# A change to a kernel

A Trainium2 kernel in Tile for eight cores. Each change is traced through the code before it is run; then its result is given, and at the end why.

## The inputs

From the reference program:

~~~python
kernel_name = 'mk_decoder_postln_d1_seqx_r4_3c2bed'
~~~

The reference program's inputs, by name, type and shape, before any split over the cores:

~~~text
x: bfloat16 [1, 2048, 256]
ctx_1024: bfloat16 [1, 1601, 256]
L0_attn_W_in: bfloat16 [256, 256]
L0_attn_b_in: bfloat16 [256]
L0_attn_log_A: bfloat16 [16, 16]
L0_attn_B_p: bfloat16 [16, 16]
L0_attn_C_p: bfloat16 [16, 16]
L0_attn_W_out: bfloat16 [256, 256]
L0_attn_b_out: bfloat16 [256]
L0_attn_gamma: bfloat16 [256]
L0_attn_beta: bfloat16 [256]
L0_xattn_Wq: bfloat16 [256, 512]
L0_xattn_Wk: bfloat16 [256, 512]
L0_xattn_Wv: bfloat16 [256, 512]
L0_xattn_Wo: bfloat16 [512, 256]
L0_xattn_bo: bfloat16 [256]
L0_ffn_router_w: bfloat16 [16, 256]
L0_ffn_gate_up_proj: bfloat16 [16, 256, 512]
L0_ffn_down_proj: bfloat16 [16, 256, 256]
L0_ffn_shared_gate_w: bfloat16 [1024, 256]
L0_ffn_shared_up_w: bfloat16 [1024, 256]
L0_ffn_shared_down_w: bfloat16 [256, 1024]
~~~

## The kernel

This version passes the check below.

~~~python
import numpy as np
from concourse import mybir
import concourse.bass as bass
from concourse import masks
F32 = mybir.dt.float32
BF = mybir.dt.bfloat16
FR = mybir.dt.float32r
I32 = mybir.dt.int32
F16 = mybir.dt.float16
A = mybir.ActivationFunctionType
OP = mybir.AluOpType
AX = mybir.AxisListType
EPS = 1e-5
W = 32
NX = 7
NW = 16 + NX
NS = NW * W
CH = 7
KB = 705
def input_shard_spec():
    return {
        "x": (None, ("core_a", "core_b", "hbm"), None),
        "L0_xattn_Wk": (None, ("core_a", "core_b")),
        "L0_xattn_Wv": (None, ("core_a", "core_b")),
    }
def _table():
    p = np.arange(128)
    e = np.arange(16.0)
    t = {}
    t["U"] = (p[:, None] < p[None, :]).astype(np.float32)
    t["pri"] = np.tile(16.0 - e, (128, 2))
    t["thr"] = np.tile(np.repeat(W * np.arange(1, NX + 1), 16), (128, 1))
    j = np.arange(NX)[:, None]
    t["jid"] = np.tile((j + 15 - e[None, :15]).reshape(-1), (128, 1))
    t["jwt"] = np.tile(np.broadcast_to(16.0 ** (j % 4), (NX, 15)).reshape(-1), (128, 1))
    t["sid"] = p[:, None] + 128.0 * np.arange(6)[None, :]
    off, cols = {}, 0
    for n, v in t.items():
        off[n] = (cols, v.shape[1])
        cols += v.shape[1]
    return np.ascontiguousarray(np.concatenate(list(t.values()), 1).astype(np.float32)), off
def kernel(tc, ins, outs):
    nc = tc.nc
    ALL = [list(range(8))]
    blob_np, off = _table()
    blob_d = nc.inline_tensor(blob_np, name="tbl_const")
    iota_d = nc.inline_tensor(np.tile(np.arange(NS), (128, 1)).astype(np.float16), name="tbl_iota")
    rt_np = np.zeros((8, 128, 9), np.float32)
    for r in range(8):
        if r:
            rt_np[r, :, r - 1] = 1.0
        rt_np[r, :, 8] = 1.0 if r % 2 == 0 else (np.arange(128) >= 63)
    rt_d = nc.inline_tensor(rt_np, name="tbl_rank")
    from contextlib import ExitStack
    es = ExitStack()
    sb = es.enter_context(tc.sbuf_pool(name="sb", bufs=1))
    wk = es.enter_context(tc.sbuf_pool(name="wk", bufs=2))
    ps = es.enter_context(tc.psum_pool(name="ps", bufs=1))
    def S(name="S"):
        return ps.tile([128, 1024], F32, name=name, tag="S", bufs=2)
    def M(dt=F32, name="M"):
        return ps.tile([128, 512 if dt == F32 else 1024], dt, name=name, tag="M", bufs=4)
    def after(inst, dep):
        tc.add_manual_dep(inst.ins, dep.ins.name, mybir.DependencyInfo(mybir.DependencyClass.Sync, mybir.DependencyReason.DATA), reason="order of loads")
    w2 = lambda n: ins[n][:, :].rearrange("(c p) d -> p c d", p=128)
    ms = es.enter_context(tc.manual_schedule())
    def order(inst, dep):
        tc.add_manual_dep(inst.ins, dep.ins.name, mybir.DependencyInfo(mybir.DependencyClass.NoSync, mybir.DependencyReason.DATA), reason="order")
    def tr(out, in_, ident):
        nc.tensor.transpose(out, in_, ident)
    x_sb = sb.tile([128, 2, 256], BF, name="x_sb")
    win = sb.tile([128, 2, 256], BF, name="win")
    ctx = sb.tile([128, CH, 256], BF, name="ctx", tag="tA")
    rt = sb.tile([128, 9], F32, name="rt")
    rmask = rt[:, 0:8]
    bin_r = sb.tile([1, 256], BF, name="bin_r")
    cols = sb.tile([128, 3, 2], BF, name="cols")
    colv = lambda n: ins[n][:, :].flatten().rearrange("(c p) -> p c", p=128)
    wkk = sb.tile([128, 2, 128], BF, name="wkk")
    wv = sb.tile([128, 2, 128], BF, name="wv")
    wout = sb.tile([128, 2, 256], BF, name="wout")
    bout_r = sb.tile([1, 256], BF, name="bout_r")
    bcast = sb.tile([128, 2, 256], BF, name="bcast")
    wqb = sb.tile([128, 2, 512], BF, name="wqb")
    wob = sb.tile([128, 4, 256], BF, name="wob")
    nc.scalar.dma_start(out=x_sb[:], in_=ins["x"][0].rearrange("(c p) d -> p c d", p=128))
    nc.scalar.dma_start(out=win[:], in_=w2("L0_attn_W_in"))
    nc.scalar.dma_start(out=cols[:, 0, :], in_=colv("L0_attn_log_A"))
    nc.scalar.dma_start(out=cols[:, 1, :], in_=colv("L0_attn_B_p"))
    nc.sync.dma_start(out=bin_r[:], in_=ins["L0_attn_b_in"][:].unsqueeze(0))
    pid = nc.sync.partition_id()
    nc.sync.dma_start(out=ctx[:], in_=ins["ctx_1024"][0][bass.ds((pid % 2) * KB, CH * 128)].rearrange("(j p) d -> p j d", p=128))
    nc.sync.dma_start(out=wout[:], in_=w2("L0_attn_W_out"))
    nc.sync.dma_start(out=wkk[:], in_=w2("L0_xattn_Wk"))
    nc.sync.dma_start(out=wqb[:], in_=w2("L0_xattn_Wq"))
    nc.sync.dma_start(out=wv[:], in_=w2("L0_xattn_Wv"))
    nc.sync.dma_start(out=rt[:], in_=rt_d[bass.ds(pid, 1), :, :].rearrange("o p j -> (o p) j"))
    fall = sb.tile([128, 8, 2], F32, name="fall")
    kall = sb.tile([128, 8, CH * 128], BF, name="kall")
    vall = sb.tile([128, 8, CH, 130], BF, name="vall")
    idb = sb.tile([128, 128], BF, name="idb")
    idf = sb.tile([128, 128], F32, name="idf")
    vmine = sb.tile([128, CH, 2, 65], BF, name="vmine")
    masks.make_identity(nc, idb[:])
    cc_ctx = tc.collective(replica_groups=ALL, shared_outs=[fall[:], kall[:], vall[:]], sems=3)
    cc = cc_ctx.__enter__()
    sem_f, sem_k, sem_v = cc.sems
    nc.gpsimd.dma_start(out=cols[:, 2, :], in_=colv("L0_attn_C_p"))
    nc.gpsimd.dma_start(out=bout_r[:], in_=ins["L0_attn_b_out"][:].unsqueeze(0))
    for i, n in ((1, "L0_attn_beta"), (0, "L0_attn_gamma")):
        nc.gpsimd.dma_start(out=bcast[:, i, :], in_=ins[n][:].partition_broadcast(128))
    nc.gpsimd.memset(vmine[:, :, :, 64:65], 1.0)
    nc.gpsimd.tensor_copy(idf[:], idb[:])
    ones_b = sb.tile([128, 256], BF, name="ones_b")
    nc.vector.memset(ones_b[:], 1.0)
    ones_f = sb.tile([128, 16], F32, name="ones_f")
    nc.vector.memset(ones_f[:], 1.0)
    zero_f = sb.tile([128, 1], F32, name="zero_f")
    nc.vector.memset(zero_f[:], 0.0)
    nhalf = sb.tile([128, 1], F32, name="nhalf")
    nc.vector.memset(nhalf[:], -0.5)
    mean_b = sb.tile([128, 1], BF, name="mean_b")
    nc.vector.memset(mean_b[:], 1.0 / 256)
    ones_r = sb.tile([1, 128], FR, name="ones_r")
    nc.vector.tensor_copy(ones_r[:], ones_b[0:1, 0:128])
    a = sb.tile([128, 2], F32, name="a")
    nc.scalar.activation(a[:], cols[:, 0, :], A.Exp)
    nc.vector.tensor_scalar(a[:], a[:], 1.0, None, OP.add)
    nc.vector.reciprocal(a[:], a[:])
    def warm(n):
        p = M(name="warm")
        for i in range(n):
            nc.tensor.matmul(p[:, 0:256], ones_b[:, 0:128], ones_b[:], start=True, stop=True)
    warm(8)
    xT = sb.tile([128, 2, 256], BF, name="xT")
    winT = sb.tile([128, 2, 256], BF, name="winT")
    for src, dst, eng in ((x_sb, xT, nc.vector.tensor_copy), (win, winT, nc.scalar.copy)):
        p = M(BF)
        for k in range(2):
            for c in range(2):
                tr(p[:, k * 256 + c * 128:k * 256 + c * 128 + 128], src[:, c, k * 128:k * 128 + 128], idb[:])
        eng(dst[:].rearrange("p a b -> p (a b)"), p[:, 0:512])
    warm(3)
    sloc = sb.tile([128, 2, 256], F32, name="sloc", tag="tF")
    fin = sb.tile([128, 2], F32, name="fin")
    for ec in range(2):
        ph = M()
        o = ph[:, 0:256]
        nc.tensor.matmul(o, bin_r[:, ec * 128:ec * 128 + 128], ones_b[0:1, :], start=True, stop=False)
        for k in range(2):
            nc.tensor.matmul(o, winT[:, k, ec * 128:ec * 128 + 128], xT[:, k, :], start=False, stop=(k == 1))
        nc.vector.tensor_tensor_scan(sloc[:, ec, :], a[:, ec:ec + 1].to_broadcast([128, 256]), o, 0.0, OP.mult, OP.add)
    nc.vector.tensor_copy(fin[:], sloc[:, :, 255])
    inc = cc.remote_dma_broadcast_einops(fall[:], fin[:], remote_sem=sem_f, repeat="R p f -> S p R f")
    cc.wait_inc(sem_f, inc, acquire=[fall[:]])
    woT = sb.tile([128, 2, 256], FR, name="woT")
    pw_ = M(BF, name="pw")
    pm = M(name="pm")
    for ec in range(2):
        for c in range(2):
            tr(pw_[:, ec * 256 + c * 128:ec * 256 + c * 128 + 128], wout[:, c, ec * 128:ec * 128 + 128], idb[:])
        for c in range(2):
            nc.tensor.matmul(pm[:, ec:ec + 1], wout[:, c, ec * 128:ec * 128 + 128], mean_b[:], start=(c == 0), stop=(c == 1))
    bc = sb.tile([128, 2], F32, name="bc")
    nb = sb.tile([128, 2], F32, name="nb")
    nc.vector.tensor_tensor(bc[:], cols[:, 1, :], cols[:, 2, :], OP.mult)
    nc.vector.scalar_tensor_tensor(nb[:], pm[:, 0:2], -1.0, bc[:], OP.mult, OP.mult)
    for ec in range(2):
        nc.scalar.activation(woT[:, ec, :], pw_[:, ec * 256:ec * 256 + 256], A.Identity, scale=bc[:, ec:ec + 1], bias=nb[:, ec:ec + 1])
    bmean = sb.tile([1, 1], F32, name="bmean")
    bj = sb.tile([1, 256], F32, name="bj")
    boc = sb.tile([1, 256], FR, name="boc")
    nc.scalar.activation(bj[:], bout_r[:], A.Copy, scale=-1.0 / 256, accum_out=bmean[:])
    nc.scalar.activation(boc[:], bout_r[:], A.Identity, bias=bmean[:])
    apw = sb.tile([128, 2, 256], F32, name="apw", tag="tH")
    for ec in range(2):
        nc.vector.tensor_tensor_scan(apw[:, ec, :], a[:, ec:ec + 1].to_broadcast([128, 256]), zero_f[:].to_broadcast([128, 256]), 1.0, OP.mult, OP.add)
    ctxT = sb.tile([128, 2, CH * 128], BF, name="ctxT", tag="tB")
    for k in range(2):
        p = M(BF)
        for j in range(CH):
            tr(p[:, j * 128:j * 128 + 128], ctx[:, j, k * 128:k * 128 + 128], idb[:])
        nc.scalar.copy(ctxT[:, k, :], p[:, 0:CH * 128])
    kmine = sb.tile([128, CH * 128], BF, name="kmine")
    for o_, n in ((0, 512), (512, 384)):
        p = M()
        for k in range(2):
            nc.tensor.matmul(p[:, 0:n], wkk[:, k, :], ctxT[:, k, o_:o_ + n], start=(k == 0), stop=(k == 1))
        nc.scalar.copy(kmine[:, o_:o_ + n], p[:, 0:n])
    inc = cc.remote_dma_broadcast_einops(kall[:], kmine[:], remote_sem=sem_k, repeat="R p f -> S p R f")
    cc.wait_inc(sem_k, inc, acquire=[kall[:]])
    cs = sb.tile([128, 2, 8], F32, name="cs")
    cj = sb.tile([128, 2, 8], F32, name="cj")
    carry = sb.tile([128, 2], F32, name="carry")
    for ec in range(2):
        nc.vector.tensor_tensor_scan(cs[:, ec, :], apw[:, ec, 255:256].to_broadcast([128, 8]), fall[:, :, ec], 0.0, OP.mult, OP.add)
    for ec in range(2):
        nc.vector.scalar_tensor_tensor(cj[:, ec, :], cs[:, ec, :], 1.0, rmask, OP.mult, OP.mult, accum_out=carry[:, ec:ec + 1])
    st = sb.tile([128, 2, 256], FR, name="st")
    x1 = sb.tile([128, 2, 256], F32, name="x1", tag="tG")
    x1T = sb.tile([128, 2, 256], FR, name="x1T")
    qT = sb.tile([128, 4, 256], FR, name="qT")
    xb = sb.tile([128, 2, 256], F32, name="xb", tag="tE")
    wq = sb.tile([128, 2, 512], FR, name="wq", tag="tC")
    for c in range(2):
        nc.gpsimd.tensor_tensor(xb[:, c, :], x_sb[:, c, :], bcast[:, 1, :], OP.add)
    nc.gpsimd.tensor_copy(wq[:], wqb[:])
    def layernorm(srcs, dsts):
        stt = wk.tile([128, 2, 6], F32, name="stt")
        mv = wk.tile([128, 2, 2], F32, name="mv")
        rs = wk.tile([128, 2], F32, name="rs")
        for c in range(2):
            nc.vector.bn_stats(stt[:, c, :], srcs[c])
            nc.vector.bn_aggr(mv[:, c, :], stt[:, c, :])
            nc.vector.tensor_scalar(rs[:, c:c + 1], mv[:, c, 1:2], EPS, None, OP.add)
            nc.gpsimd.tensor_tensor(rs[:, c:c + 1], rs[:, c:c + 1], nhalf[:], OP.pow)
        for c in range(2):
            nc.vector.tensor_scalar(dsts[c], srcs[c], mv[:, c, 0:1], rs[:, c:c + 1], OP.subtract, OP.mult)
    CS = [(c, slice(c * 128, c * 128 + 128)) for c in range(2)]
    for c, sl in CS:
        for ec in range(2):
            nc.vector.scalar_tensor_tensor(st[:, ec, sl], apw[:, ec, sl], carry[:, ec:ec + 1], sloc[:, ec, sl], OP.mult, OP.add)
    os_, ss = [], wk.tile([128, 2], F32, name="ss")
    r1s = [wk.tile([128, 256], F32, name="r1") for c in range(2)]
    for c, sl in CS:
        po = M()
        o = po[:, 0:256]
        os_.append(o)
        nc.tensor.matmul(o, ones_r[:], boc[:], start=True, stop=False)
        for ec in range(2):
            nc.tensor.matmul(o, st[:, ec, sl], woT[:, ec, :], start=False, stop=(ec == 1))
    for c, sl in CS:
        sq = wk.tile([128, 256], F32, name="sq")
        nc.scalar.activation(sq[:], os_[c], A.Square, accum_out=ss[:, c:c + 1])
        nc.vector.tensor_scalar(ss[:, c:c + 1], ss[:, c:c + 1], 1.0 / 256, EPS, OP.mult, OP.add)
        nc.gpsimd.tensor_tensor(ss[:, c:c + 1], ss[:, c:c + 1], nhalf[:], OP.pow)
    for j0, nj in ((0, 4), (4, 3)):
        p = M()
        for i in range(nj):
            j = j0 + i
            for k in range(2):
                nc.tensor.matmul(p[:, i * 128:i * 128 + 128], ctxT[:, k, j * 128:j * 128 + 128], wv[:, k, :], start=(k == 0), stop=(k == 1))
        pvw = p[:].rearrange("p (j h d) -> p j h d", j=4, h=2)
        if j0 == 0:
            nc.scalar.copy(vmine[:, 0, :, 0:64], pvw[:, 0])
            nc.scalar.mul(vmine[:, 1, :, 0:64], pvw[:, 1], rt[:, 8:9])
            nc.scalar.copy(vmine[:, 2:4, :, 0:64], pvw[:, 2:4])
        else:
            nc.scalar.copy(vmine[:, 4:7, :, 0:64], pvw[:, 0:3])
    nc.gpsimd.tensor_copy(vmine[:, 1, :, 64], rt[:, 8:9].to_broadcast([128, 2]))
    inc = cc.remote_dma_broadcast_einops(vall[:], vmine[:].rearrange("p j h d -> p j (h d)"), remote_sem=sem_v, repeat="R p j f -> S p R j f")
    cc.wait_inc(sem_v, inc, acquire=[vall[:]])
    cc_ctx.__exit__(None, None, None)
    for c, sl in CS:
        nc.vector.scalar_tensor_tensor(r1s[c][:], os_[c], ss[:, c:c + 1], bcast[:, 0, :], OP.mult, OP.mult)
        nc.vector.tensor_tensor(r1s[c][:], r1s[c][:], xb[:, c, :], OP.add)
    layernorm([r[:] for r in r1s], [x1[:, c, :] for c in range(2)])
    for c, sl in CS:
        p = M()
        for k in range(2):
            tr(p[:, k * 128:k * 128 + 128], x1[:, c, k * 128:k * 128 + 128], idf[:])
        nc.scalar.copy(x1T[:, :, sl], p[:, 0:256].rearrange("p (k t) -> p k t", k=2))
    def queries(hp):
        p = M()
        for k in range(2):
            nc.tensor.matmul(p[:, 0:256], wq[:, k, hp * 128:hp * 128 + 128], x1T[:, k, :], start=(k == 0), stop=(k == 1))
        nc.vector.tensor_scalar(qT[:, hp, :], p[:, 0:256], 0.125, None, OP.mult)
    wo = sb.tile([128, 4, 256], FR, name="wo")
    blob = sb.tile([128, blob_np.shape[1]], F32, name="blob")
    iota = sb.tile([128, NS], F16, name="iota")
    rw = sb.tile([16, 256], BF, name="rw")
    bo_b = sb.tile([1, 256], BF, name="bo_b")
    bo_r = sb.tile([1, 256], FR, name="bo_r")
    idr = sb.tile([128, 128], FR, name="idr")
    onr = sb.tile([128, 128], FR, name="onr")
    neg_f = sb.tile([128, 16], F32, name="neg_f")
    hTX = sb.tile([128, 2, 1024], BF, name="hTX")
    einv = sb.tile([128, 2], F32, name="einv")
    sgn = sb.tile([128, 8, 256], BF, name="sgn", tag="sgn")
    sun = sb.tile([128, 8, 256], BF, name="sun")
    sdn = sb.tile([128, 2, 1024], BF, name="sdn")
    wgu = sb.tile([128, 16, 2, 512], BF, name="wgu")
    wdn = sb.tile([128, 16, 2, 256], BF, name="wdn")
    gu, dn = ins["L0_ffn_gate_up_proj"], ins["L0_ffn_down_proj"]
    late = [(bo_b[:], ins["L0_xattn_bo"][:].unsqueeze(0)), (wob[:], w2("L0_xattn_Wo")), (rw[:], ins["L0_ffn_router_w"][:, :]), (sgn[:], w2("L0_ffn_shared_gate_w")), (sun[:], w2("L0_ffn_shared_up_w")),
            (sdn[:], w2("L0_ffn_shared_down_w")), (blob[:], blob_d[:, :]), (iota[:], iota_d[:, :])]
    for g in range(4):
        late.append((wgu[:, 4 * g:4 * g + 4], gu[4 * g:4 * g + 4].rearrange("e (k p) f -> p e k f", p=128)))
    for g in range(2):
        late.append((wdn[:, 8 * g:8 * g + 8], dn[8 * g:8 * g + 8].rearrange("e (k p) f -> p e k f", p=128)))
    def T(n):
        o, w = off[n]
        return blob[:, o:o + w]
    kr = {}
    def keys(hp, half):
        if half == 0:
            kr[hp] = wk.tile([128, 13 * 128], FR, name="kr")
            return nc.vector.tensor_copy(kr[hp][:, 0:896], kall[:, 2 * hp, :])
        return nc.vector.tensor_copy(kr[hp][:, 896:1664], kall[:, 2 * hp + 1, 128:896])
    gate = None
    attnT = sb.tile([128, 4, 256], FR, name="attnT")
    chunks = [(0, j) for j in range(CH)] + [(1, j) for j in range(1, CH)]
    units = [(hp, i) for hp in range(4) for i in range(13)]
    gate = keys(0, 0)
    queries(0)
    for o_, i_ in late:
        after(nc.sync.dma_start(out=o_, in_=i_), gate)
    pvs = {}
    recs = sb.tile([128, 4, 2, 2, 1], F32, name="recs")
    def finish_heads(hp):
        pv = pvs[hp]
        attn = wk.tile([128, 2, 2, 64], F32, name="attn")
        rec = recs[:, hp]
        pvv = pv[:, 0:260].rearrange("p (c h d) -> p c h d", c=2, h=2)
        nc.vector.reciprocal(rec, pvv[:, :, :, 64:65])
        for c in range(2):
            nc.vector.tensor_tensor(attn[:, c, :, :], pvv[:, c, :, 0:64], rec[:, c].to_broadcast([128, 2, 64]), OP.mult)
        return attn
    def heads_T(hp, attn):
        p = M()
        for c in range(2):
            tr(p[:, c * 128:c * 128 + 128], attn[:, c, :, :].rearrange("p h d -> p (h d)"), idf[:])
        nc.vector.tensor_copy(attnT[:, hp, :], p[:, 0:256])
    def scores(u):
        s = S()
        sv = s[:].rearrange("p (h j t) -> p h j t", h=2, j=2)
        pt = wk.tile([128, 2, 2, 256], BF, name="pt", tag="pt", bufs=5)
        for i in range(2):
            hp, ci = units[u + i]
            for h in range(2):
                hs = slice(64 * h, 64 * h + 64)
                nc.tensor.matmul(sv[:, h, i, :], kr[hp][hs, ci * 128:ci * 128 + 128], qT[hs, hp, :], start=True, stop=True)
        nc.scalar.activation(pt[:], sv, A.Exp)
        return pt
    def weighted(u, pt):
        for i in range(2):
            hp, ci = units[u + i]
            if ci == 0:
                pvs[hp] = M(name="pv")
            half, j = chunks[ci]
            for c in range(2):
                for h in range(2):
                    q = (c * 2 + h) * 65
                    nc.tensor.matmul(pvs[hp][:, q:q + 65], pt[:, h, i, c * 128:c * 128 + 128], vall[:, 2 * hp + half, j, h * 65:h * 65 + 65],
                                     start=(ci == 0 and c == 0 and h == 0), stop=(ci == 12), skip_group_check=True)
            if ci == 12 and hp < 3:
                done.append((hp, finish_heads(hp)))
    sgT = sb.tile([128, 2, 1024], BF, name="sgT")
    suT = sb.tile([128, 2, 1024], BF, name="suT")
    sdT = sb.tile([128, 8, 256], BF, name="sdT")
    rwT = sb.tile([128, 2, 16], FR, name="rwT")
    u_b = sb.tile([128, 128], BF, name="u_b")
    def prep(i, eng=nc.vector.tensor_copy):
        p = M(BF)
        if i < 16:
            src, dst, k, f0 = (sgn, sun)[i // 8], (sgT, suT)[i // 8], (i // 4) % 2, 2 * (i % 4)
            for f in range(2):
                tr(p[:, f * 128:f * 128 + 128], src[:, f0 + f, k * 128:k * 128 + 128], idb[:])
            nc.vector.tensor_copy(dst[:, k, f0 * 128:f0 * 128 + 256], p[:, 0:256])
        elif i < 24:
            k, f0 = (i // 4) % 2, 2 * (i % 4)
            for f in range(2):
                tr(p[:, f * 128:f * 128 + 128], sdn[:, k, (f0 + f) * 128:(f0 + f) * 128 + 128], idb[:])
            eng(sdT[:, f0:f0 + 2, k * 128:k * 128 + 128], p[:, 0:256].rearrange("p (f h) -> p f h", f=2))
        else:
            for k in range(2):
                tr(p[:, k * 16:k * 16 + 16], rw[:, k * 128:k * 128 + 128], idb[0:16, 0:16])
            nc.vector.tensor_copy(rwT[:].rearrange("p a b -> p (a b)"), p[:, 0:32])
            nc.gpsimd.tensor_copy(u_b[:], T("U"))
    x2 = sb.tile([128, 2, 256], F32, name="x2", tag="tE")
    x2b = sb.tile([128, 2, 256], BF, name="x2b")
    x2r = sb.tile([128, 2, 256], FR, name="x2r", tag="tF")
    x2T = sb.tile([128, 2, 256], BF, name="x2T")
    hsh = sb.tile([128, 8, 256], BF, name="hsh", tag="sgn")
    mx = sb.tile([128, 2, 1], F32, name="mx")
    eq = sb.tile([128, 2, 16], F32, name="eq")
    vm = sb.tile([128, 2, 1], F32, name="vm")
    oh = sb.tile([128, 2, 16], BF, name="oh")
    sc = sb.tile([128, 2, 1], F32, name="sc")
    mm = lambda o, l, r, s0, s1: nc.tensor.matmul(o, l, r, start=s0, stop=s1, skip_group_check=True)
    okr = sb.tile([128, 16], F32, name="okr")
    okc = sb.tile([128, 1], F32, name="okc")
    unsafe = sb.tile([1, 1], I32, name="unsafe")
    def residual(po):
        for c, sl in CS:
            mm(po[:, c * 256:c * 256 + 256], ones_r[:], bo_r[:], c == 0, False)
            for k in range(2):
                mm(po[:, c * 256 + k * 128:c * 256 + k * 128 + 128], x1T[:, k, sl], idr[:], False, False)
    def project(po, hp, cs=(0, 1)):
        for c in cs:
            mm(po[:, c * 256:c * 256 + 256], attnT[:, hp, c * 128:c * 128 + 128], wo[:, hp, :], False, hp == 3)
    def shared(i, on_pool=True):
        s = S()
        for w_, b in ((sgT, 0), (suT, 512)):
            for f in range(2):
                for k in range(2):
                    mm(s[:, b + f * 256:b + f * 256 + 256], w_[:, k, (2 * i + f) * 128:(2 * i + f) * 128 + 128], x2T[:, k, :], k == 0, k == 1)
        sg = wk.tile([128, 512], BF, name="sg", tag="pt", bufs=5)
        nc.scalar.activation(sg[:], s[:, 0:512], A.Silu)
        dst = hsh[:, 2 * i:2 * i + 2, :].rearrange("p a b -> p (a b)")
        if on_pool:
            up = wk.tile([128, 512], BF, name="up", tag="pt", bufs=5)
            nc.scalar.copy(up[:], s[:, 512:1024])
            nc.gpsimd.tensor_tensor(dst, sg[:], up[:], OP.mult)
        else:
            nc.vector.tensor_tensor(dst, sg[:], s[:, 512:1024], OP.mult)
    def row_max_attention():
        with tc.For_i(0, 8) as it:
            ks = wk.tile([128, 13 * 128], FR, name="kr")
            qs = wk.tile([128, 128], FR, name="qs", tag="r1")
            vs = wk.tile([128, 2, CH, 130], BF, name="vs", tag="kr")
            nc.vector.tensor_copy(ks[:, 0:896], kall[:, bass.ds(it & 6, 1), :].rearrange("p o k -> p (o k)"))
            nc.vector.tensor_copy(ks[:, 896:1664], kall[:, bass.ds((it & 6) + 1, 1), 128:896].rearrange("p o k -> p (o k)"))
            nc.vector.tensor_copy(qs[:], qT[:].rearrange("p a b -> p (a b)")[:, bass.ds(it * 128, 128)])
            nc.vector.tensor_copy(vs[:], vall[:, bass.ds(it & 6, 2)])
            pv, pe, pa = M(name="pv"), M(BF), M()
            ss_ = [S(), S()]
            e, eT = [wk.tile([128, 1024], BF, name="pt", tag="pt", bufs=5) for _ in range(2)]
            for h in range(2):
                hs = slice(64 * h, 64 * h + 64)
                mxs = wk.tile([128, 4], F32, name="mxs")
                parts = []
                for b_, (o_, n) in enumerate(((0, 896), (896, 768))):
                    s = ss_[b_]
                    parts.append((s, o_, n))
                    for q in range(0, n, 512):
                        m = min(512, n - q)
                        nc.tensor.matmul(s[:, q:q + m], qs[hs, :], ks[hs, o_ + q:o_ + q + m], start=True, stop=True)
                    nc.vector.tensor_reduce(mxs[:, b_:b_ + 1], s[:, 0:n], AX.X, OP.max)
                nc.vector.tensor_tensor(mxs[:, 2:3], mxs[:, 0:1], mxs[:, 1:2], OP.max)
                nc.vector.tensor_scalar(mxs[:, 3:4], mxs[:, 2:3], -1.0, None, OP.mult)
                for s, o_, n in parts:
                    nc.scalar.activation(e[:, 0:n], s[:, 0:n], A.Exp, bias=mxs[:, 3:4])
                    for i in range(n // 128):
                        tr(pe[:, i * 128:i * 128 + 128], e[:, i * 128:i * 128 + 128], idb[:])
                    nc.vector.tensor_copy(eT[:, 0:n], pe[:, 0:n])
                    for i in range(n // 128):
                        ci = o_ // 128 + i
                        half, j = chunks[ci]
                        nc.tensor.matmul(pv[:, h * 65:h * 65 + 65], eT[:, i * 128:i * 128 + 128], vs[:, half, j, h * 65:h * 65 + 65],
                                         start=(ci == 0 and h == 0), stop=(ci == 12), skip_group_check=True)
            at = wk.tile([128, 2, 64], F32, name="at", tag="r1")
            rec = wk.tile([128, 2, 1], F32, name="rec1")
            pvv = pv[:, 0:130].rearrange("p (h d) -> p h d", h=2)
            nc.vector.reciprocal(rec[:], pvv[:, :, 64:65])
            nc.vector.tensor_tensor(at[:], pvv[:, :, 0:64], rec[:].to_broadcast([128, 2, 64]), OP.mult)
            tr(pa[:, 0:128], at[:].rearrange("p h d -> p (h d)"), idf[:])
            nc.vector.tensor_copy(attnT[:].rearrange("p a b -> p (a b)")[:, bass.ds(it * 128, 128)], pa[:, 0:128])
    done = []
    waiting = [scores(0), scores(2)]
    keys(0, 1)
    pieces = iter([24] + list(range(16)))
    po = None
    for u in range(0, 52, 2):
        ready = list(done)
        done.clear()
        if u < 48:
            waiting.append(scores(u + 4))
        weighted(u, waiting.pop(0))
        for hp_, at in ready:
            heads_T(hp_, at)
        hp, ci = units[u]
        if u in (2, 4, 6):
            queries(u // 2)
        if hp < 3 and ci in (4, 5):
            keys(hp + 1, 0)
        if hp < 3 and ci in (6, 7):
            keys(hp + 1, 1)
        if u == 6:
            nc.gpsimd.tensor_copy(wo[:], wob[:])
            nc.gpsimd.tensor_copy(bo_r[:], bo_b[:])
            nc.gpsimd.tensor_copy(idr[:], idb[:])
            nc.gpsimd.tensor_copy(onr[:], ones_b[:, 0:128])
            nc.gpsimd.memset(neg_f[:], -1.0)
            nc.gpsimd.memset(hTX[:], 0.0)
            nc.gpsimd.memset(einv[:], float(np.exp(-1.0)))
        if u >= 8:
            i = next(pieces, None)
            if i is not None:
                prep(i)
        if u == 42:
            po = M(name="po")
            residual(po)
        if u in (44, 46, 48):
            project(po, (u - 44) // 2)
    nc.scalar.activation(okc[:], zero_f[:], A.Silu)
    rfl = recs[:].rearrange("p a b c o -> p (a b c o)")
    V = nc.vector
    pvv = pvs[3][:, 0:260].rearrange("p (c h d) -> p c h d", c=2, h=2)
    at = wk.tile([128, 2, 2, 64], F32, name="attn")
    V.reciprocal(recs[:, 3], pvv[:, :, :, 64:65])
    V.tensor_tensor(at[:, 0], pvv[:, 0, :, 0:64], recs[:, 3, 0].to_broadcast([128, 2, 64]), OP.mult)
    V.tensor_scalar(okr[:], rfl, 1e-25, None, OP.is_ge)
    V.tensor_tensor(at[:, 1], pvv[:, 1, :, 0:64], recs[:, 3, 1].to_broadcast([128, 2, 64]), OP.mult)
    V.scalar_tensor_tensor(okr[:], rfl, 1e25, okr[:], OP.is_le, OP.mult, accum_out=okc[:])
    p, pf = M(), M(name="pf")
    aT = lambda c: p[:, c * 128:c * 128 + 128]
    for c in range(2):
        tr(aT(c), at[:, c].rearrange("p h d -> p (h d)"), idf[:])
        nc.scalar.copy(attnT[:, 3, c * 128:c * 128 + 128], aT(c))
    mm(pf[0:1, 0:1], okc[:], ones_f[:, 0:1], True, True)
    for c in range(2):
        project(po, 3, (c,))
    V.tensor_scalar(unsafe[:], pf[0:1, 0:1], 2047.5, None, OP.is_lt)
    stt = sb.tile([128, 2, 6], F32, name="stt2")
    mv = sb.tile([128, 2, 2], F32, name="mv2")
    rs = sb.tile([128, 2], F32, name="rs2")
    nmr = sb.tile([128, 1], F32, name="nmr")
    pos = [po[:, c * 256:c * 256 + 256] for c in range(2)]
    def moments(srcs):
        for c in range(2):
            V.bn_stats(stt[:, c, :], srcs[c])
            V.bn_aggr(mv[:, c, :], stt[:, c, :])
            V.tensor_scalar(rs[:, c:c + 1], mv[:, c, 1:2], EPS, None, OP.add)
            nc.gpsimd.tensor_tensor(rs[:, c:c + 1], rs[:, c:c + 1], nhalf[:], OP.pow)
    def normalise(dsts, srcs):
        V.tensor_scalar(dsts[0], srcs[0], mv[:, 0, 0:1], rs[:, 0:1], OP.subtract, OP.mult)
        V.scalar_tensor_tensor(nmr[:], mv[:, 1, 0:1], -1.0, rs[:, 1:2], OP.mult, OP.mult)
        nc.scalar.activation(dsts[1], srcs[1], A.Identity, scale=rs[:, 1:2], bias=nmr[:])
    moments(pos)
    flag = nc.values_load(unsafe[0:1, 0:1], min_val=0, max_val=1, skip_runtime_bounds_check_because="a comparison's result is 0 or 1")
    with tc.If(flag != 0, preferred_fallthrough_block=False):
        row_max_attention()
        residual(po)
        for hp_ in range(4):
            project(po, hp_)
        moments(pos)
        nc.scalar.activation(okc[:], zero_f[:], A.Silu)
    normalise([x2[:, c, :] for c in range(2)], pos)
    pl = M(name="pl")
    for c, sl in CS:
        p = M()
        for k in range(2):
            tr(p[:, k * 128:k * 128 + 128], x2[:, c, k * 128:k * 128 + 128], idf[:])
        nc.scalar.copy(x2r[:, :, sl], p[:, 0:256].rearrange("p (k t) -> p k t", k=2))
        V.tensor_copy(x2T[:, :, sl], x2r[:, :, sl])
        nc.gpsimd.tensor_copy(x2b[:, c, :], x2[:, c, :])
    for c, sl in CS:
        for k in range(2):
            mm(pl[:, c * 16:c * 16 + 16], x2r[:, k, sl], rwT[:, k, :], c == 0 and k == 0, k == 1)
    pri = T("pri").rearrange("p (c e) -> p c e", c=2)
    plv = pl[:, 0:32].rearrange("p (c e) -> p c e", c=2)
    b16 = lambda ap: ap.to_broadcast([128, 2, 16])
    V.tensor_reduce(mx[:, :, 0], plv, AX.X, OP.max)
    nc.gpsimd.tensor_tensor(sc[:, :, 0], einv[:], mx[:, :, 0], OP.pow)
    V.tensor_tensor(eq[:], plv, b16(mx[:]), OP.is_equal)
    V.tensor_tensor(eq[:], eq[:], pri, OP.mult)
    V.tensor_reduce(vm[:, :, 0], eq[:], AX.X, OP.max)
    V.tensor_tensor(oh[:], pri, b16(vm[:]), OP.is_equal)
    shared(0)
    ob1 = ones_b[:, 0:128]
    mm(pl[:, 32:48], ob1, oh[:, 0, :], False, False)
    mm(pl[:, 32:48], ob1, oh[:, 1, :], False, True)
    mm(pl[:, 48:64], u_b[:], oh[:, 0, :], False, True)
    mm(pl[:, 64:80], ob1, oh[:, 0, :], False, False)
    mm(pl[:, 64:80], u_b[:], oh[:, 1, :], False, True)
    g3 = sb.tile([128, NX, 16], F32, name="g3")
    nx = sb.tile([128, 16], F32, name="nx")
    cum = sb.tile([128, 16], F32, name="cum")
    d1 = sb.tile([128, 16], F32, name="d1")
    pr = sb.tile([128, 2, 16], F32, name="pr")
    pd = sb.tile([128, 2, 16], F32, name="pd")
    sm = sb.tile([128, 8, 2], F32, name="sm")
    perm = sb.tile([128, 2, NS], BF, name="perm", tag="tA")
    permT = sb.tile([128, 6, 256], BF, name="permT", tag="tB")
    slotm, slot = sm[:, 4, :], sm[:, 7, :]
    SM = 16 * W
    SX = NX * W
    V.tensor_scalar(sm[:, 2, :], vm[:, :, 0], -float(W), 16.0 * W, OP.mult, OP.add)
    V.tensor_scalar(sc[:], sc[:], 1.0, None, OP.add)
    V.tensor_tensor(pr[:], pl[:, 48:80].rearrange("p (c e) -> p c e", c=2), oh[:], OP.mult)
    V.reciprocal(sc[:], sc[:])
    V.tensor_reduce(sm[:, 0, :], pr[:], AX.X, OP.add)
    V.tensor_tensor(g3[:], pl[:, 32:48].unsqueeze(1).to_broadcast([128, NX, 16]), T("thr").rearrange("p (k e) -> p k e", k=NX), OP.is_gt)
    V.tensor_scalar(sm[:, 1, :], sm[:, 0, :], float(W), 4096.0, OP.is_ge, OP.mult)
    V.tensor_tensor(sm[:, 3, :], sm[:, 0, :], sm[:, 2, :], OP.add)
    V.tensor_reduce(nx[:], g3[:].rearrange("p k e -> p e k"), AX.X, OP.add)
    V.tensor_tensor(slotm, sm[:, 3, :], sm[:, 1, :], OP.add)
    V.tensor_tensor_scan(cum[:], neg_f[:], nx[:], 16.0, OP.add, OP.add)
    for h in range(2):
        for c in range(2):
            V.tensor_scalar(perm[:, c, h * 256:h * 256 + 256], iota[:, h * 256:h * 256 + 256], slotm[:, c:c + 1], sc[:, c, :], OP.is_equal, OP.mult)
    V.tensor_tensor(d1[:], cum[:], nx[:], OP.subtract)
    xe = sb.tile([1, NX, 15], F32, name="xe")
    xs = sb.tile([1, 2], F32, name="xs")
    xi = sb.tile([1, 2], I32, name="xi")
    jid = T("jid")[0:1].rearrange("p (k e) -> p k e", k=NX)
    jwt = T("jwt")[0:1].rearrange("p (k e) -> p k e", k=NX)
    V.tensor_tensor(xe[:], cum[0:1, 0:15].unsqueeze(1).to_broadcast([1, NX, 15]), jid, OP.is_le)
    V.tensor_tensor(pd[:], d1[:].unsqueeze(1).to_broadcast([128, 2, 16]), oh[:], OP.mult)
    for i, (a_, b_) in enumerate(((0, 4), (4, NX))):
        V.scalar_tensor_tensor(xe[:, a_:b_], xe[:, a_:b_], 1.0, jwt[:, a_:b_], OP.mult, OP.mult, accum_out=xs[:, i:i + 1])
    V.tensor_reduce(sm[:, 5, :], pd[:], AX.X, OP.add)
    V.tensor_copy(xi[:], xs[:])
    V.scalar_tensor_tensor(sm[:, 6, :], sm[:, 0, :], float(W), sm[:, 5, :], OP.is_ge, OP.mult)
    V.scalar_tensor_tensor(slot, sm[:, 6, :], float(W), sm[:, 3, :], OP.mult, OP.add)
    for c in range(2):
        V.tensor_scalar(perm[:, c, SM:NS], iota[:, SM:NS], slot[:, c:c + 1], sc[:, c, :], OP.is_equal, OP.mult)
    dg = sb.tile([128, 2, 128], FR, name="dg", tag="tG")
    for c in range(2):
        V.tensor_scalar(dg[:, c, :], idf[:], slot[:, c:c + 1], None, OP.mult)
    srow = sb.tile([128, 256], F16, name="srow")
    kflat = kall[:].rearrange("p a b -> p (a b)")
    kview = lambda o, n: kflat[:, o:o + 2 * n].rearrange("p (k s) -> p k s", k=2)
    xsT, hT, xsX = kview(0, SM), kview(2 * SM, SM), kview(4 * SM, SX)
    ys = vall[:].rearrange("p a b c -> p (a b c)")[:, 0:6 * 256].rearrange("p (q f) -> p q f", q=6)
    pout = None
    def gather(dst, o_, n, eng):
        p = M()
        for k in range(2):
            for c in range(2):
                mm(p[:, k * 256:k * 256 + n], x2b[:, c, k * 128:k * 128 + 128], perm[:, c, o_:o_ + n], c == 0, c == 1)
        eng(dst, p[:].rearrange("p (k s) -> p k s", k=2)[:, :, 0:n])
    def gate_up(g):
        s = S()
        for i in range(8):
            w = 8 * g + i
            for f in range(4):
                q = f * 256 + i * W
                for k in range(2):
                    mm(s[:, q:q + W], wgu[:, w, k, f * 128:f * 128 + 128], xsT[:, k, w * W:w * W + W], k == 0, k == 1)
                yield
        sv = s[:].rearrange("p (f s) -> p f s", f=4)
        sg = wk.tile([128, 2, 256], BF, name="sg2", tag="pt", bufs=5)
        nc.scalar.activation(sg[:], sv[:, 0:2], A.Silu)
        V.tensor_tensor(hT[:, :, g * 256:g * 256 + 256], sg[:], sv[:, 2:4], OP.mult)
    def down(g):
        p = M()
        for b in range(2):
            for k in range(2):
                for i in range(4):
                    w = 8 * g + 4 * b + i
                    mm(p[32 * i:32 * i + 32, b * 256:b * 256 + 256], hT[:, k, w * W:w * W + W], wdn[:, w, k, :], k == 0, k == 1)
                yield
        (nc.scalar.copy, V.tensor_copy)[g](ys[:, 2 * g:2 * g + 2, :], p[:].rearrange("p (q h) -> p q h", q=2))
    XG = ((0, 1, 2, 3), (4, 5, 6))
    def gate_up_x():
        s = S()
        for j in range(NX):
            for f in range(4):
                q = f * 256 + j * W
                for k in range(2):
                    mm(s[:, q:q + W], wgu[:, bass.ds(ex[j], 1), k, f * 128:f * 128 + 128].rearrange("p o f -> p (o f)"), xsX[:, k, j * W:j * W + W], k == 0, k == 1)
                    yield
        sv = s[:].rearrange("p (f s) -> p f s", f=4)
        sg = wk.tile([128, 2, 256], BF, name="sg2", tag="pt", bufs=5)
        nc.scalar.activation(sg[:, :, 0:SX], sv[:, 0:2, 0:SX], A.Silu)
        for g in range(2):
            n = len(XG[g])
            o_ = lambda ap: ap[:, :, g * 128:g * 128 + n * W].rearrange("p k (j s) -> p k j s", j=n)
            for k in range(2):
                V.tensor_tensor(diag(k, g, n), o_(sg[:])[:, k], o_(sv[:, 2:4])[:, k], OP.mult)
    def diag(k, g, n):
        return hTX[:, k, g * 512:g * 512 + n * 160].rearrange("p (j s) -> p j s", j=n)[:, :, 0:W]
    def down_x():
        p = M()
        for g in range(2):
            for i, j in enumerate(XG[g]):
                for k in range(2):
                    mm(p[:, g * 256:g * 256 + 256], hTX[:, k, j * 128:j * 128 + 128], wdn[:, bass.ds(ex[j], 1), k, :].rearrange("p o f -> p (o f)"), g == 0 and i == 0 and k == 0, i == len(XG[g]) - 1 and k == 1)
                    yield
        V.tensor_copy(ys[:, 4, :], p[:, 0:256])
        nc.scalar.copy(ys[:, 5, :], p[:, 256:512])
    def scatter(qs, last=False):
        for c in range(2):
            for q in qs:
                m = 128
                mm(pout[:, c * 256:c * 256 + 256], permT[0:m, q, c * 128:c * 128 + 128], ys[0:m, q, :], False, last and q == 5)
                yield
    def shared_down(fs):
        for c in range(2):
            for f in fs:
                mm(pout[:, c * 256:c * 256 + 256], hsh[:, f, c * 128:c * 128 + 128], sdT[:, f, :], False, False)
                yield
    def shared_one(f):
        p = M()
        for w_, b in ((sgT, 0), (suT, 256)):
            for k in range(2):
                mm(p[:, b:b + 256], w_[:, k, f * 128:f * 128 + 128], x2T[:, k, :], k == 0, k == 1)
                yield
        sg = wk.tile([128, 256], BF, name="sg1", tag="pt", bufs=5)
        nc.scalar.activation(sg[:], p[:, 0:256], A.Silu)
        V.tensor_tensor(hsh[:, f, :], sg[:], p[:, 256:512], OP.mult)
    def pout_start():
        nonlocal pout
        pout = M(name="pout")
        for c, sl in CS:
            for k in range(2):
                mm(pout[:, c * 256 + k * 128:c * 256 + k * 128 + 128], x2r[:, k, sl], idr[:], c == 0 and k == 0, False)
                yield
    def slot_rows():
        p = M()
        for c in range(2):
            mm(p[:, c * 128:c * 128 + 128], onr[:], dg[:, c, :], True, True)
            yield
        nc.scalar.copy(srow[:], p[:, 0:256])
        for q in range(6):
            V.tensor_scalar(permT[:, q, :], srow[:], T("sid")[:, q:q + 1], None, OP.is_equal)
    def merge(slow, fast, lead=0):
        fast = iter(fast)
        for i, _ in enumerate(slow):
            if i >= lead:
                next(fast, None)
        for _ in fast:
            pass
    def run(*gs):
        for g in gs:
            for _ in g:
                pass
    def chain(*gs):
        for g in gs:
            yield from g
    shared(1)
    shared(2)
    for i in range(16, 24):
        prep(i, nc.scalar.copy)
    gather(xsT[:, :, 0:256], 0, 256, nc.scalar.copy)
    gather(xsT[:, :, 256:512], 256, 256, nc.scalar.copy)
    run(gate_up(0))
    gather(xsX, SM, SX, nc.scalar.copy)
    ex = []
    for i, n in ((0, 4), (1, NX - 4)):
        v = nc.tensor.value_load(xi[0:1, i:i + 1], min_val=0, max_val=16 ** n - 1)
        ex += [(v >> (4 * j)) & 15 for j in range(n)]
    merge(chain(gate_up(1), shared_one(6), shared_one(7), pout_start(), slot_rows(), shared_down(range(0, 6))), gate_up_x(), 20)
    run(down(0), down(1))
    merge(scatter((0, 1, 2, 3)), down_x())
    run(shared_down((6, 7)), scatter((4, 5), True))
    ob = sb.tile([128, 2, 256], BF, name="ob", tag="tH")
    oall = sb.tile([128, 2, 8, 256], BF, name="oall", tag="tC")
    dst = outs[0][0].rearrange("(r c p) d -> c p r d", c=2, p=128)
    with tc.collective(replica_groups=ALL, shared_outs=[oall[:]], sems=2) as cc:
        pos = [pout[:, c * 256:c * 256 + 256] for c in range(2)]
        moments(pos)
        normalise([ob[:, c, :] for c in range(2)], pos)
        for c in range(2):
            inc = cc.remote_dma_broadcast_einops(oall[:, c], ob[:, c, :], remote_sem=cc.sems[c], repeat="R p f -> S p R f")
            cc.wait_inc(cc.sems[c], inc, acquire=[oall[:, c]])
        for c in range(2):
            (nc.sync, nc.scalar)[c].dma_start(out=dst[c], in_=oall[:, c])
    es.close()
~~~

## The check

Each version is built for the chip and then run in the instruction-level simulator with its race detector on. The run must end, and the outputs must be finite and agree with the reference within bounds. A version can fail by a data race, a semaphore race, a deadlock, NaN or inf, wrong values, a read of memory that it has not written, or a refusal by the build. The simulator fills memory that was never written with NaN and refuses most reads of bytes that still belong to an earlier tile. Tile gives a tile its slot at its first write; tiles of one tag take their slots in the order in which the code first writes them, while other ready work may be reordered; a deadlock over slots is found when the kernel is built.

## Change 1, to the kernel above

~~~diff
--- before.py
+++ after.py
@@ -357,11 +357,6 @@
             for f in range(2):
                 tr(p[:, f * 128:f * 128 + 128], src[:, f0 + f, k * 128:k * 128 + 128], idb[:])
             nc.vector.tensor_copy(dst[:, k, f0 * 128:f0 * 128 + 256], p[:, 0:256])
-        elif i < 24:
-            k, f0 = (i // 4) % 2, 2 * (i % 4)
-            for f in range(2):
-                tr(p[:, f * 128:f * 128 + 128], sdn[:, k, (f0 + f) * 128:(f0 + f) * 128 + 128], idb[:])
-            eng(sdT[:, f0:f0 + 2, k * 128:k * 128 + 128], p[:, 0:256].rearrange("p (f h) -> p f h", f=2))
         else:
             for k in range(2):
                 tr(p[:, k * 16:k * 16 + 16], rw[:, k * 128:k * 128 + 128], idb[0:16, 0:16])
@@ -381,14 +376,16 @@
     okr = sb.tile([128, 16], F32, name="okr")
     okc = sb.tile([128, 1], F32, name="okc")
     unsafe = sb.tile([1, 1], I32, name="unsafe")
-    def residual(po):
+    def residual(po, bias, xs):
         for c, sl in CS:
-            mm(po[:, c * 256:c * 256 + 256], ones_r[:], bo_r[:], c == 0, False)
-            for k in range(2):
-                mm(po[:, c * 256 + k * 128:c * 256 + k * 128 + 128], x1T[:, k, sl], idr[:], False, False)
+            if bias:
+                mm(po[c][:, 0:256], ones_r[:], bo_r[:], True, False)
+            if xs:
+                for k in range(2):
+                    mm(po[c][:, k * 128:k * 128 + 128], x1T[:, k, sl], idr[:], False, False)
     def project(po, hp, cs=(0, 1)):
         for c in cs:
-            mm(po[:, c * 256:c * 256 + 256], attnT[:, hp, c * 128:c * 128 + 128], wo[:, hp, :], False, hp == 3)
+            mm(po[c][:, 0:256], attnT[:, hp, c * 128:c * 128 + 128], wo[:, hp, :], False, hp == 3)
     def shared(i, on_pool=True):
         s = S()
         for w_, b in ((sgT, 0), (suT, 512)):
@@ -413,7 +410,7 @@
             nc.vector.tensor_copy(ks[:, 896:1664], kall[:, bass.ds((it & 6) + 1, 1), 128:896].rearrange("p o k -> p (o k)"))
             nc.vector.tensor_copy(qs[:], qT[:].rearrange("p a b -> p (a b)")[:, bass.ds(it * 128, 128)])
             nc.vector.tensor_copy(vs[:], vall[:, bass.ds(it & 6, 2)])
-            pv, pe, pa = M(name="pv"), M(BF), M()
+            pv, pe = M(name="pv"), M(BF)
             ss_ = [S(), S()]
             e, eT = [wk.tile([128, 1024], BF, name="pt", tag="pt", bufs=5) for _ in range(2)]
             for h in range(2):
@@ -444,8 +441,8 @@
             pvv = pv[:, 0:130].rearrange("p (h d) -> p h d", h=2)
             nc.vector.reciprocal(rec[:], pvv[:, :, 64:65])
             nc.vector.tensor_tensor(at[:], pvv[:, :, 0:64], rec[:].to_broadcast([128, 2, 64]), OP.mult)
-            tr(pa[:, 0:128], at[:].rearrange("p h d -> p (h d)"), idf[:])
-            nc.vector.tensor_copy(attnT[:].rearrange("p a b -> p (a b)")[:, bass.ds(it * 128, 128)], pa[:, 0:128])
+            tr(pv[:, 256:384], at[:].rearrange("p h d -> p (h d)"), idf[:])
+            nc.vector.tensor_copy(attnT[:].rearrange("p a b -> p (a b)")[:, bass.ds(it * 128, 128)], pv[:, 256:384])
     done = []
     waiting = [scores(0), scores(2)]
     keys(0, 1)
@@ -478,11 +475,12 @@
             i = next(pieces, None)
             if i is not None:
                 prep(i)
-        if u == 42:
-            po = M(name="po")
-            residual(po)
-        if u in (44, 46, 48):
-            project(po, (u - 44) // 2)
+        if u == 44:
+            po = [M(name="po") for c in range(2)]
+            residual(po, True, False)
+        if u in (46, 48, 50):
+            project(po, (u - 46) // 2)
+    residual(po, False, True)
     nc.scalar.activation(okc[:], zero_f[:], A.Silu)
     rfl = recs[:].rearrange("p a b c o -> p (a b c o)")
     V = nc.vector
@@ -493,7 +491,7 @@
     V.tensor_scalar(okr[:], rfl, 1e-25, None, OP.is_ge)
     V.tensor_tensor(at[:, 1], pvv[:, 1, :, 0:64], recs[:, 3, 1].to_broadcast([128, 2, 64]), OP.mult)
     V.scalar_tensor_tensor(okr[:], rfl, 1e25, okr[:], OP.is_le, OP.mult, accum_out=okc[:])
-    p, pf = M(), M(name="pf")
+    p, pf = M(), S(name="pf")
     aT = lambda c: p[:, c * 128:c * 128 + 128]
     for c in range(2):
         tr(aT(c), at[:, c].rearrange("p h d -> p (h d)"), idf[:])
@@ -506,7 +504,7 @@
     mv = sb.tile([128, 2, 2], F32, name="mv2")
     rs = sb.tile([128, 2], F32, name="rs2")
     nmr = sb.tile([128, 1], F32, name="nmr")
-    pos = [po[:, c * 256:c * 256 + 256] for c in range(2)]
+    pos = [po[c][:, 0:256] for c in range(2)]
     def moments(srcs):
         for c in range(2):
             V.bn_stats(stt[:, c, :], srcs[c])
@@ -521,12 +519,19 @@
     flag = nc.values_load(unsafe[0:1, 0:1], min_val=0, max_val=1, skip_runtime_bounds_check_because="a comparison's result is 0 or 1")
     with tc.If(flag != 0, preferred_fallthrough_block=False):
         row_max_attention()
-        residual(po)
+        residual(po, True, True)
         for hp_ in range(4):
             project(po, hp_)
         moments(pos)
         nc.scalar.activation(okc[:], zero_f[:], A.Silu)
+    sd_p = ps.tile([128, 2048], BF, name="sd_p", tag="S", bufs=2)
+    for f in range(8):
+        for k in range(2):
+            tr(sd_p[:, f * 256 + k * 128:f * 256 + k * 128 + 128], sdn[:, k, f * 128:f * 128 + 128], idb[:])
+    warm(4)
     normalise([x2[:, c, :] for c in range(2)], pos)
+    sd_copy = lambda h: V.tensor_copy(sdT[:, 4 * h:4 * h + 4, :].rearrange("p f d -> p (f d)"), sd_p[:, h * 1024:h * 1024 + 1024])
+    sd_copy(0)
     pl = M(name="pl")
     for c, sl in CS:
         p = M()
@@ -535,6 +540,7 @@
         nc.scalar.copy(x2r[:, :, sl], p[:, 0:256].rearrange("p (k t) -> p k t", k=2))
         V.tensor_copy(x2T[:, :, sl], x2r[:, :, sl])
         nc.gpsimd.tensor_copy(x2b[:, c, :], x2[:, c, :])
+    sd_copy(1)
     for c, sl in CS:
         for k in range(2):
             mm(pl[:, c * 16:c * 16 + 16], x2r[:, k, sl], rwT[:, k, :], c == 0 and k == 0, k == 1)
@@ -665,12 +671,12 @@
         for c in range(2):
             for q in qs:
                 m = 128
-                mm(pout[:, c * 256:c * 256 + 256], permT[0:m, q, c * 128:c * 128 + 128], ys[0:m, q, :], False, last and q == 5)
+                mm(pout[c][:, 0:256], permT[0:m, q, c * 128:c * 128 + 128], ys[0:m, q, :], False, last and q == 5)
                 yield
     def shared_down(fs):
         for c in range(2):
             for f in fs:
-                mm(pout[:, c * 256:c * 256 + 256], hsh[:, f, c * 128:c * 128 + 128], sdT[:, f, :], False, False)
+                mm(pout[c][:, 0:256], hsh[:, f, c * 128:c * 128 + 128], sdT[:, f, :], False, False)
                 yield
     def shared_one(f):
         p = M()
@@ -683,10 +689,10 @@
         V.tensor_tensor(hsh[:, f, :], sg[:], p[:, 256:512], OP.mult)
     def pout_start():
         nonlocal pout
-        pout = M(name="pout")
+        pout = [M(name="pout") for c in range(2)]
         for c, sl in CS:
             for k in range(2):
-                mm(pout[:, c * 256 + k * 128:c * 256 + k * 128 + 128], x2r[:, k, sl], idr[:], c == 0 and k == 0, False)
+                mm(pout[c][:, k * 128:k * 128 + 128], x2r[:, k, sl], idr[:], k == 0, False)
                 yield
     def slot_rows():
         p = M()
@@ -711,9 +717,6 @@
         for g in gs:
             yield from g
     shared(1)
-    shared(2)
-    for i in range(16, 24):
-        prep(i, nc.scalar.copy)
     gather(xsT[:, :, 0:256], 0, 256, nc.scalar.copy)
     gather(xsT[:, :, 256:512], 256, 256, nc.scalar.copy)
     run(gate_up(0))
@@ -722,15 +725,15 @@
     for i, n in ((0, 4), (1, NX - 4)):
         v = nc.tensor.value_load(xi[0:1, i:i + 1], min_val=0, max_val=16 ** n - 1)
         ex += [(v >> (4 * j)) & 15 for j in range(n)]
-    merge(chain(gate_up(1), shared_one(6), shared_one(7), pout_start(), slot_rows(), shared_down(range(0, 6))), gate_up_x(), 20)
+    merge(chain(shared_one(4), shared_one(5), gate_up(1), shared_one(6), shared_one(7), slot_rows(), pout_start(), shared_down(range(0, 4))), gate_up_x(), 8)
     run(down(0), down(1))
-    merge(scatter((0, 1, 2, 3)), down_x())
+    merge(chain(scatter((0, 1, 2, 3)), shared_down((4, 5))), down_x())
     run(shared_down((6, 7)), scatter((4, 5), True))
     ob = sb.tile([128, 2, 256], BF, name="ob", tag="tH")
     oall = sb.tile([128, 2, 8, 256], BF, name="oall", tag="tC")
     dst = outs[0][0].rearrange("(r c p) d -> c p r d", c=2, p=128)
     with tc.collective(replica_groups=ALL, shared_outs=[oall[:]], sems=2) as cc:
-        pos = [pout[:, c * 256:c * 256 + 256] for c in range(2)]
+        pos = [pout[c][:, 0:256] for c in range(2)]
         moments(pos)
         normalise([ob[:, c, :] for c in range(2)], pos)
         for c in range(2):
~~~

### Trace

1. The hunks in order.
 - `prep` loses its `i < 24` branch (the `sdT` transposes).
 - `residual` takes `bias, xs` and a list; `project` indexes `po[c]`. Each half now has its own PSUM bank.
 - `row_max_attention` drops `pa` and transposes into `pv[:, 256:384]`.
 - In the loop, `po` becomes two M tiles at u == 44, the projections move to 46, 48, 50, and the x1 part follows the loop.
 - `pf` moves from tag M to tag S.
 - `sd_p` (tag S, 2048 bf16) gets 16 transposes, then `warm(4)` and two `sd_copy` calls.
 - `pout` becomes two M tiles; `scatter`, `shared_down` and `pout_start` follow.
 - `shared(2)` and the `prep(16..23)` loop go; `shared_one(4)`, `shared_one(5)` join the chain, whose order, lead and `shared_down` ranges change.

2. Does anything still call the deleted branch? `pieces = iter([24] + list(range(16)))` yields 24, then 0 to 15, and the `range(16, 24)` loop is gone. 24 reaches the `else`, which still writes `rwT` and `u_b`. Closed.

3. Are the PSUM sizes legal? `sd_p` is 2048 × 2 = 4096 bytes, equal to 1024 fp32, so tag S stays at two slots of two banks. M stays at four single banks, 8 in all. Each transpose covers 128 bf16 = 256 bytes; f = 3, k = 1 ends at column 1024, byte 2048, so none crosses a bank. The output dtype is that of `sdn`, and runs are even and word-aligned, which is where the Trainium skill's PSUM page says 2-byte transposes land at their own addresses.

4. Does `sdT` keep its layout? The old code put the transpose of `sdn[:, k, f*128..]` at `sdT[:, f, k*128..]`. The new one puts it at `sd_p` column `f*256 + k*128`; `sd_copy(h)` moves columns h*1024 on into `sdT[:, 4h:4h+4, :]`. For f = 5, k = 1: column 1408, minus 1024 = 384, which is row 1, column 128 of the second half: `sdT[:, 5, 128:256]`. Both copies are written before any `shared_down`, on VectorE, which may read PSUM.

5. Can four M slots hold the loop? `pvs[2]` gets its last read in `finish_heads(2)` at u = 38 (unit 38 is ci 12). Unit 39 starts `pvs[3]`. At u = 40 `heads_T(2)` and the last prep (17 pieces, u = 8 to 40) each use one short-lived tile. At u = 44 `pvs[3]`, `po[0]` and `po[1]` are live: three. After the loop `p = M()` is the fourth; `pf` is in S, where the score tiles have all been read by their Exp. No first write waits on a reader that stands later in the code.

6. Is the accumulation into `po` right with the new order? `residual(po, True, False)` issues `ones_r × bo_r` with start True on columns 0 to 255 of each bank, so the bits are set there. Projections 0, 1, 2 then accumulate. Is `attnT[2]` present at u = 50? It was written at u = 40. `residual(po, False, True)` adds x1 with start False onto set bits, and `project(po, 3, (c,))` comes last with stop. `bo_r` and `idr` were written at u == 6. The sum has the same terms as before.

7. The fallback branch: live across the `If` are `po[0]` and `po[1]`; `pvs[3]` and `p` have had their last reads (`at`, the `attnT` copies). `pv` and `pe` make four, and `ss_` takes both S slots, `pf` having been read into `unsafe` before `flag`. So is the transpose into `pv` harmful? The transpose follows `at`, which depends on the reads of `pvv`, and the accumulation is over (ci 12 for h = 1). Columns 256 to 383 are outside 0 to 129 and inside 512. The copy into `attnT` reads what was just written. `residual(po, True, True)` restarts each bank with its own start, so the stale sum is overwritten across all 256 columns.

8. The added block after the `If`: `sd_p` takes a free S slot; `sdn` was loaded by the `late` list and Tile orders the read. `warm(4)` takes an M slot while both `po` halves are live: three at most. Then `normalise` reads `po`, ending both. Next first writes are `p` for c = 0, `p` for c = 1, `pl`: enough slots. `sd_copy(1)` stands before `shared(0)` and `shared(1)`, so the S slot of `sd_p` is released by an earlier VectorE instruction. That copy needs only PE work issued earlier, so no cycle forms.

9. Is every block of `hsh` still written before its read? `shared(0)` and `shared(1)` write f = 0 to 3. `shared_one(4)`, `(5)`, `(6)`, `(7)` write the rest, each finishing its VectorE multiply when the chain resumes it. The reads: `range(0, 4)` at the end of the first merge, `(4, 5)` in the second, `(6, 7)` last. Each f is added exactly once for each c.

10. The merge by hand: slow steps 0–3 and 4–7 are `shared_one(4)` and `(5)`; 8–39 `gate_up(1)`; 40–47 `shared_one(6)`, `(7)`; 48–49 `slot_rows`; 50–53 `pout_start`; 54–61 `shared_down`. With lead 8, `gate_up_x` starts at step 8, after the first `gate_up(1)` yield. It has 7 × 4 × 2 = 56 yields: 54 are taken in the loop, 2 drained. S holds `gate_up(1)` and `gate_up_x`: two slots, `gate_up(0)` having ended in its `hT` multiply. Does the yield between k = 0 and k = 1 in `gate_up_x` let another start clear its bits? The interleaved matmuls write other tiles, hence other banks.

11. Tail of M: each `shared_one` tile and the `slot_rows` tile ends before the next. Then `pout` holds two, and `down(0)`, `down(1)` the other two, both evacuated before `down_x` takes one. `pout_start` puts start at k == 0 of each bank: columns 0–127 overwritten, bits of 128–255 cleared, so k = 1 overwrites there too. `scatter` reads `permT`, written in `slot_rows`, and `ys` rows 0–3 from `down`; rows 4 and 5 are read only after `down_x` has been drained. The `pt` tag tiles are each written and read in order over five slots.

12. Weighing: the names agree (`po[c]`, `pout[c]`, `pos` in both places), and sums, slots and writers are all accounted for. The riskiest new access is the transpose into the live `pv` bank with M at exactly four tiles; the read of `pvv` through `at` and the early last read of `pvs[3]` close it. The forecast is a pass.

Verdict before the run: it passes the check (chance of passing: 87 in 100).

### Result

The version passed the check.

## Why change 1 passed

A near version deadlocked:

~~~text
concourse.bass_interp.DeadlockException: Deadlock detected!
Tile M_993 (needed by I-973, BassTileLoopBlock from kernel.py::405) is waiting for a slot of tag 'M' (without tag= or offset=, a tile's tag is its name) of pool 'ps' (bufs=4); only 2 of that tag's slots are held (by po_891, po_892), but this control-flow block can't start until as many are free as its body uses.
If the tiles on a line above must be live at the same time, raise bufs= for their tag or give some of them another tag.
Core 0 deadlocked waiting for tile slot M_993 (space=PSUM, bytes=262144, tag=Some("M_ps_101")) in instruction I-973
[cut]
~~~

From that version to this one:

~~~diff
--- before.py
+++ after.py
@@ -411,5 +411,5 @@
             nc.vector.tensor_copy(qs[:], qT[:].rearrange("p a b -> p (a b)")[:, bass.ds(it * 128, 128)])
             nc.vector.tensor_copy(vs[:], vall[:, bass.ds(it & 6, 2)])
-            pv, pe, pa = M(name="pv"), M(BF), M()
+            pv, pe = M(name="pv"), M(BF)
             ss_ = [S(), S()]
             e, eT = [wk.tile([128, 1024], BF, name="pt", tag="pt", bufs=5) for _ in range(2)]
@@ -442,6 +442,6 @@
             nc.vector.reciprocal(rec[:], pvv[:, :, 64:65])
             nc.vector.tensor_tensor(at[:], pvv[:, :, 0:64], rec[:].to_broadcast([128, 2, 64]), OP.mult)
-            tr(pa[:, 0:128], at[:].rearrange("p h d -> p (h d)"), idf[:])
-            nc.vector.tensor_copy(attnT[:].rearrange("p a b -> p (a b)")[:, bass.ds(it * 128, 128)], pa[:, 0:128])
+            tr(pv[:, 256:384], at[:].rearrange("p h d -> p (h d)"), idf[:])
+            nc.vector.tensor_copy(attnT[:].rearrange("p a b -> p (a b)")[:, bass.ds(it * 128, 128)], pv[:, 256:384])
     done = []
     waiting = [scores(0), scores(2)]
~~~

The tight place is tag `M` with `bufs=4` inside the `If`. Change 1 makes `po` two tiles, and both stay live across the branch: the branch writes them again and `normalise` reads them after it. That leaves two slots for the loop body of `row_max_attention`.

The body now asks for exactly two, by `pv, pe = M(name="pv"), M(BF)`. The near version also had `pa = M()`, so three. Its message says that only 2 slots are held, "by po_891, po_892", and that the block "can't start until as many are free as its body uses". With 4 slots, 2 held and 3 needed, the block can never start, since `po` is released only after the `If`. That rule comes from the message. In the kernel before the change, one `po` tile plus `pv`, `pe`, `pa` made four.

Removing `pa` moves the transpose into `pv[:, 256:384]`. That is safe in the code: accumulation used columns 0 to 129, both heads have stopped, and `at`, the transpose's operand, already depends on the reads of `pvv`. The next trip's first `pv` matmul has `start` true and its reads of `pvv` stay in columns 0 to 129. The two `ss_` tiles need both `S` slots; `pf` and the score tiles have had their reads by then.

On a chip. No chip run of this version is shown, and a pass in the simulator leaves that open.

The trace in hindsight. The forecast was right. Step 7 decided it: two `po` halves plus `pv` and `pe` make four, with the transpose moved into `pv`. The near version's run confirms the count at the loop.

Step 10 holds where it says that `gate_up_x` starts "after the first `gate_up(1)` yield". `merge` calls `next(fast)` when i reaches 8, and that slow item is the first `gate_up(1)` yield itself; the words fit, and the 54 taken and 2 drained of 56 recount correctly over 62 slow steps.

Step 7 counted the slots but did not state that this loop block needs all its body's slots free before it starts; the message supplies that. The result settles the slot doubts of steps 5, 8 and 11 for the build.

To carry over. When a change splits a PSUM tile that stays live across an `If` or loop, add the slots held across it to all the other slots of the same tag that the body uses, and compare the sum with `bufs`.
